# A change to a kernel

A Trainium2 kernel in Tile for eight cores. Each change is traced through the code before it is run; then its result is given, and at the end why.

## The inputs

From the reference program:

~~~python
kernel_name = 'mk_adaln_d1_jaxref_r2_dcf314'
~~~

The reference program's inputs, by name, type and shape, before any split over the cores:

~~~text
L0_attn_x: bfloat16 [2, 4096, 512]
L0_attn_x_r: bfloat16 [1, 1, 512]
L0_attn_x_w: bfloat16 [1, 1, 512]
L0_attn_x_k: bfloat16 [1, 1, 512]
L0_attn_x_v: bfloat16 [1, 1, 512]
L0_attn_x_a: bfloat16 [1, 1, 512]
L0_attn_x_g: bfloat16 [1, 1, 512]
L0_attn_W_r: bfloat16 [512, 512]
L0_attn_W_w: bfloat16 [512, 512]
L0_attn_W_k: bfloat16 [512, 512]
L0_attn_W_v: bfloat16 [512, 512]
L0_attn_W_a: bfloat16 [512, 512]
L0_attn_W_g: bfloat16 [512, 512]
L0_attn_W_out: bfloat16 [512, 512]
L0_attn_b_out: bfloat16 [512]
L0_attn_gn_w: bfloat16 [512]
L0_attn_gn_b: bfloat16 [512]
L0_ffn_W1: bfloat16 [512, 2048]
L0_ffn_b1: bfloat16 [2048]
L0_ffn_W2: bfloat16 [2048, 512]
L0_ffn_b2: bfloat16 [512]
L0_c: bfloat16 [2, 512]
L0_wmod: bfloat16 [512, 3072]
~~~

## The kernel

This version passes the check below. Parts that the changes do not touch are left out, as marked.

~~~python
import ml_dtypes
import numpy as np
import concourse.bass as bass
from concourse import mybir
from concourse.libnrt import ArmIdentity
from concourse.kernels.custom_comms.operand import get_peer_info
BF = mybir.dt.bfloat16
F32 = mybir.dt.float32
ALU = mybir.AluOpType
ACT = mybir.ActivationFunctionType
ENG = mybir.EngineType
GROUPS = [list(range(8))]
ALL = ("core_a", "core_b", "hbm")
LN_EPS = 1e-5
GN_EPS = 0.00064
ORDER = ["w", "k", "a", "v", "r", "g"]
def input_shard_spec():
    spec = {f"L0_attn_W_{j}": (("core_a", "core_b"), None) for j in ORDER}
    spec["L0_attn_W_out"] = (ALL, None)
    spec["L0_wmod"] = (None, ALL)
    return spec
def _tables():
# ... lines 23 to 38 left out
def kernel(tc, ins, outs):
# ... lines 40 to 44 left out
    V, S, G, T, SP = nc.vector, nc.scalar, nc.gpsimd, nc.tensor, nc.sync
# ... lines 46 to 50 left out
    with tc.sbuf_pool(name="per", bufs=1) as per, \
# ... lines 52 to 56 left out
        xt = per.tile([128, 8, 512], BF, name="xt")
        WTo = per.tile([128, 8, 4, 64], BF, name="WTo")
        W1 = per.tile([128, 4, 2048], BF, name="W1")
        W2 = per.tile([128, 16, 512], BF, name="W2")
        cst = per.tile([128, 512], BF, name="cst")
        ident, Cm, Bm, ones = (cst[:, i * 128:(i + 1) * 128] for i in range(4))
        tb = per.tile([128, 101], F32, name="tb")
        vec = per.tile([128, 48], F32, name="vec")
        modc = per.tile([128, 24], F32, name="modc")
        rows = per.tile([128, 2, 512], BF, name="rows")
        epsl = per.tile([128, 3], F32, name="epsl")
        for i, e in enumerate((LN_EPS, GN_EPS, 512 * LN_EPS)):
            V.memset(epsl[:, i:i + 1], e)
        dec = mid.tile([128, 4, 1024], F32, name="dec")
        Pp = mid.tile([128, 4, 1024], BF, name="Pp")
        ak = mid.tile([128, 4, 1024], BF, name="ak")
        rT = mid.tile([128, 4, 1024], BF, name="rT")
        gT = mid.tile([128, 4, 1024], BF, name="gT")
        pay = mid.tile([128, 8], F32, name="pay")
        ev = mid.tile([128, 8, 8], F32, name="ev")
        carry = mid.tile([128, 32], F32, name="carry")
        zero1 = mid.tile([128, 1], F32, name="zero1")
        V.memset(zero1[:], 0.0)
        zeros = zero1[:, 0:1].to_broadcast([128, 512])
        Cc = mid.tile([128, 4, 128], BF, name="Cc")
        Dp = mid.tile([128, 4, 8], F32, name="Dp")
        Ep = mid.tile([128, 4, 8], F32, name="Ep")
        with tc.sbuf_pool(name="early", bufs=1) as early, \
                tc.sbuf_pool(name="rot", bufs=2) as rot:
            WT = [early.tile([128, 8, 4, 128], BF, name=f"WT{j}") for j in range(3)] + [WTo]
            hT = early.tile([128, 4, 1032], BF, name="hT")
            xxT = early.tile([128, 4, 1024], BF, name="xxT")
            c8 = early.tile([8, 128], BF, name="c8")
            vr = early.tile([48, 128], BF, name="vr")
            wm = early.tile([128, 4, 384], BF, name="wm")
            xh = early.tile([1, 512], BF, name="xh")
            wsl = [early.tile([128, 512], BF, name=f"wsl{i}") for i in range(7)]
            def vrow(q, lo, hi, name):
                t = ins[name]
                src = t[:].rearrange("(c p) -> c p", p=128) if len(t.shape) == 1 else \
                    t[:, :, :].rearrange("a b (c p) -> (a b c) p", p=128)
                q.dma_start(out=vr[lo:hi, :], in_=src)
# ... lines 99 to 109 left out
            for n, j in enumerate(ORDER):
                vrow(SP if n % 2 else G, 4 * n, 4 * n + 4, f"L0_attn_x_{j}")
            vrow(G, 24, 28, "L0_attn_gn_w")
            vrow(G, 28, 32, "L0_attn_gn_b")
            vrow(SP, 32, 48, "L0_ffn_b1")
            cc_f = early.tile([128, 8], F32, name="cc_f")
            sg = early.tile([128, 8], F32, name="sg")
            scb = early.tile([128, 2, 4], BF, name="scb")
            mpay = early.tile([128, 6], F32, name="mpay")
            mrec = early.tile([128, 8, 6], F32, name="mrec")
            wpay = [early.tile([128, 4, 128 if j < 3 else 64], BF, name=f"wpay{j}") for j in range(4)]
            idm = early.tile([128, 2, 128], BF, name="idm")
            st = early.tile([128, 9, 6], F32, name="st")
            mv = early.tile([128, 9, 2], F32, name="mv")
            rstd = early.tile([128, 9], F32, name="rstd")
            xnh = early.tile([1, 512], BF, name="xnh")
            hh = early.tile([128, 4], F32, name="hh")
            sa, ca1, sb, cb1 = (modc[:, 4 * i:4 * i + 4] for i in (0, 1, 3, 4))
            mixc = lambda n, c: vec[:, 4 * n + c:4 * n + c + 1]
            def stats(t):
                V.bn_stats(st[:, t, :], xt[:, t, :])
            def aggr(ts):
                for t in ts:
                    V.bn_aggr(mv[:, t, :], st[:, t, :])
            def rstds(lo, hi):
                S.activation(rstd[:, lo:hi], mv[:, lo:hi, 1], ACT.Abs_reciprocal_sqrt, bias=epsl[:, 0:1])
            def normalized(t):
                xn = rot.tile([128, 512], BF, name="xn", bufs=4)
                V.tensor_scalar(out=xn[:], in0=xt[:, t, :], scalar1=mv[:, t, 0:1], scalar2=rstd[:, t:t + 1],
                                op0=ALU.subtract, op1=ALU.mult)
                return xn
            def turned(tps, t, xn):
                for c in range(4):
                    T.transpose(tps[c // 2][:, c % 2, t % 4 * 128:(t % 4 + 1) * 128], xn[:, c * 128:(c + 1) * 128], ident)
            def modulated(hf, tps):
                for c in range(4):
                    S.activation(hT[:, c, 8 + hf * 512:520 + hf * 512], tps[c // 2][:, c % 2, :], ACT.Identity,
                                 scale=ca1[:, c:c + 1], bias=sa[:, c:c + 1])
            def wblock(i):
                tp = pmm.tile([128, 4, 128], F32, name="mm")
                for ic in range(4):
                    for k in range(2):
                        T.matmul(tp[:, ic, :], lhsT=wsl[2 * i + k][:, ic * 128:(ic + 1) * 128], rhs=idm[:, k, :],
                                 start=(k == 0), stop=(k == 1))
                S.activation(wpay[i][:], tp[:], ACT.Copy)
            def lw(n, ic, oc):
                return WT[n // 2][:, 2 * oc + n % 2, ic, :]
            def scaled(n, hf, eng):
                mix = rot.tile([128, 4, 512], BF, name="mix", bufs=6)
                for c in range(4):
                    eng.tensor_scalar(out=mix[:, c, :], in0=xxT[:, c, half(hf)], scalar1=mixc(n, c), scalar2=0.0,
                                      op0=ALU.mult, op1=ALU.add)
                return mix
            def scaling(n, hf):
                mix = rot.tile([128, 4, 512], BF, name="mix", bufs=6)
                def piece(c):
                    S.activation(mix[:, c, :], xxT[:, c, half(hf)], ACT.Identity, scale=mixc(n, c))
                return mix, piece
            def summed(mix, hf, eng):
                hs = slice(8 + hf * 512, 520 + hf * 512)
                if eng is V:
                    V.tensor_tensor(out=mix[:], in0=mix[:], in1=hT[:, :, hs], op=ALU.add)
                else:
                    for c in range(4):
                        eng.tensor_tensor(out=mix[:, c, :], in0=mix[:, c, :], in1=hT[:, c, hs], op=ALU.add)
            def mixed0(hf):
                hs = slice(8 + hf * 512, 520 + hf * 512)
                mix = rot.tile([128, 4, 512], BF, name="mix", bufs=6)
                def diff(c):
                    V.tensor_tensor(out=xxT[:, c, half(hf)], in0=hT[:, c, 7 + hf * 512:519 + hf * 512], in1=hT[:, c, hs],
                                    op=ALU.subtract)
# ... lines 181 to 192 left out
            def product(n, mix, oc):
                ps = pmm.tile([128, 512], F32, name="mm")
                for ic in range(4):
                    T.matmul(ps[:], lhsT=lw(n, ic, oc), rhs=mix[:, ic, :], start=(ic == 0), stop=(ic == 3))
                return ps
            def products(n, mix, done, between=lambda oc: None):
                if n == 0:
                    pss = [pmm.tile([128, 512], F32, name="mm") for _ in range(4)]
                    for c in range(4):
                        for oc in range(4):
                            T.matmul(pss[oc][:], lhsT=lw(n, c, oc), rhs=mix[:, c, :], start=(c == 0), stop=(c == 3))
                    for oc in range(4):
                        done(oc, pss[oc])
                        between(oc)
                    return
                for oc in range(4):
                    done(oc, product(n, mix, oc))
                    between(oc)
            def half(hf):
                return slice(hf * 512, (hf + 1) * 512)
            def w_sig(hf):
                return lambda oc, ps: S.activation(dec[:, oc, half(hf)], ps[:], ACT.Sigmoid, scale=-1.0)
            def w_scan(hf, ocs=range(4)):
                for oc in ocs:
                    V.tensor_tensor_scan(out=Pp[:, oc, half(hf)], data0=dec[:, oc, half(hf)], data1=zeros,
                                         initial=1.0 if hf == 0 else Pp[:, oc, 511:512], op0=ALU.mult, op1=ALU.add)
            def k_tanh(hf):
                return lambda oc, ps: S.activation(ak[:, oc, half(hf)], ps[:], ACT.Tanh)
            al = [rT[:, :, half(hf)] for hf in range(2)]
            def a_sig(hf):
                return lambda oc, ps: S.activation(al[hf][:, oc, :], ps[:], ACT.Sigmoid)
            def a_mult(hf):
                V.tensor_tensor(out=ak[:, :, half(hf)], in0=ak[:, :, half(hf)], in1=al[hf], op=ALU.mult)
            def v_copy(hf):
                return lambda oc, ps: S.activation(al[hf][:, oc, :], ps[:], ACT.Copy)
            def v_scan(hf):
                for oc in range(4):
                    u = rot.tile([128, 512], BF, name="u")
                    V.tensor_tensor(out=u[:], in0=al[hf][:, oc, :], in1=ak[:, oc, half(hf)], op=ALU.mult)
                    V.tensor_tensor_scan(out=ak[:, oc, half(hf)], data0=dec[:, oc, half(hf)], data1=u[:],
                                         initial=0.0 if hf == 0 else ak[:, oc, 511:512], op0=ALU.mult, op1=ALU.add)
            def g_sig(hf):
                return lambda oc, ps: S.activation(gT[:, oc, half(hf)], ps[:], ACT.Sigmoid)
            def r_sig(hf):
                return lambda oc, ps: S.activation(rT[:, oc, half(hf)], ps[:], ACT.Sigmoid)
            def r_mult(hf, ocs):
                q = slice(ocs[0], ocs[-1] + 1)
                V.tensor_tensor(out=ak[:, q, half(hf)], in0=ak[:, q, half(hf)], in1=rT[:, q, half(hf)], op=ALU.mult)
                V.tensor_tensor(out=Pp[:, q, half(hf)], in0=Pp[:, q, half(hf)], in1=rT[:, q, half(hf)], op=ALU.mult)
            sgn = early.tile([128, 2, 4], F32, name="sgn")
            mag = early.tile([128, 2, 4], F32, name="mag")
            dg = gT[:, 0, :].rearrange("p (q n) -> p q n", q=8)
            gab = early.tile([128, 512], BF, name="gab")
            bo = early.tile([128, 512], BF, name="bo")
            b2 = early.tile([128, 512], BF, name="b2")
            gbb2 = per.tile([128, 512], F32, name="gbb2")
            def gate_columns():
                for k, i in ((0, 2), (1, 5)):
                    V.tensor_scalar(out=sgn[:, k, :], in0=modc[:, 4 * i:4 * i + 4], scalar1=0.0, scalar2=2.0,
                                    op0=ALU.is_ge, op1=ALU.mult)
                    V.scalar_tensor_tensor(out=mag[:, k, :], in0=modc[:, 4 * i:4 * i + 4], scalar=-1.0,
                                           in1=modc[:, 4 * i:4 * i + 4], op0=ALU.mult, op1=ALU.max)
                V.tensor_scalar(out=modc[:, 16:20], in0=modc[:, 16:20], scalar1=512 ** 0.5, scalar2=None, op0=ALU.mult)
                V.tensor_scalar(out=mag[:], in0=mag[:], scalar1=0.25, scalar2=None, op0=ALU.max)
                V.scalar_tensor_tensor(out=mag[:].rearrange("p k c -> p (k c)"), in0=sgn[:].rearrange("p k c -> p (k c)"),
                                       scalar=-1.0, in1=mag[:].rearrange("p k c -> p (k c)"), op0=ALU.add, op1=ALU.mult)
            def gate_diagonals():
                for q in range(8):
                    G.tensor_scalar(out=dg[:, q, :], in0=ident, scalar1=mag[:, q // 4, q % 4:q % 4 + 1], scalar2=0.0,
                                    op0=ALU.mult, op1=ALU.add)
            def gate_rows():
                for k in range(2):
                    pr = pgn.tile([128, 512], F32, name="cen")
                    T.matmul(pr[:], lhsT=ones, rhs=dg[:, 4 * k:4 * k + 4, :].rearrange("p c n -> p (c n)"), start=True, stop=True)
                    S.activation(rows[:, k, :], pr[:], ACT.Copy)
            def gated_bias():
                G.tensor_tensor(out=gab[:], in0=rows[:, 0, :], in1=bo[:], op=ALU.mult)
            def gated_x(ts):
                for t in ts:
                    G.tensor_tensor(out=xt[:, t, :], in0=xt[:, t, :], in1=gab[:], op=ALU.add)
            def bank(pool):
                return pool.tile([128, 512], F32, name="cen" if pool is pgn else "tp" if pool is ptp else "mm")
            def gn_front(hf, c, pool):
                sl = half(hf)
                cen = bank(pool)
                T.matmul(cen[:], lhsT=Cm, rhs=ak[:, c, sl], start=True, stop=False)
                T.matmul(cen[:], lhsT=Cc[:, c, :], rhs=Pp[:, c, sl], start=False, stop=True)
                sq = gnp.tile([128, 512], BF, name="sq", bufs=3)
                S.activation(sq[:], cen[:], ACT.Square)
                wcen = gnp.tile([128, 512], BF, name="wcen", bufs=4)
                V.tensor_scalar(out=wcen[:], in0=cen[:], scalar1=vec[:, 24 + c:25 + c], scalar2=None, op0=ALU.mult)
                return wcen, sq
            def gn_var(f, pool):
                var = bank(pool)
                T.matmul(var[:], lhsT=Bm, rhs=f[1][:], start=True, stop=True)
                return var
            def gn_rstd(var):
                rs = gnp.tile([128, 512], BF, name="rs", bufs=3)
                S.activation(rs[:], var[:], ACT.Abs_reciprocal_sqrt, bias=epsl[:, 1:2])
                return rs
            def gn_gate(hf, c, f, rs):
                wcen = f[0]
                V.tensor_tensor(out=wcen[:], in0=wcen[:], in1=rs[:], op=ALU.mult)
                V.scalar_tensor_tensor(out=gT[:, c, half(hf)], in0=wcen[:], scalar=vec[:, 28 + c:29 + c],
                                       in1=gT[:, c, half(hf)], op0=ALU.add, op1=ALU.mult)
            x1s = [dec[:, 2 * hf:2 * hf + 2, :].rearrange("p a (b f) -> p (a b) f", f=512) for hf in range(2)]
            h2s = [rT[:, :, half(hf)] for hf in range(2)]
            sms = [per.tile([128, 4], F32, name=f"sm{hf}") for hf in range(2)]
            vss = [per.tile([128, 4], F32, name=f"vs{hf}") for hf in range(2)]
            def out_mm(t, pool):
                ps = bank(pool)
                for ic in range(4):
                    T.matmul(ps[:], lhsT=gT[:, ic, t * 128:(t + 1) * 128], rhs=WTo[:, :, ic, :],
                             start=(ic == 0), stop=(ic == 3))
                return ps
            def out_x1(t, ps):
                hf, tq = t // 4, t % 4
                x1, sm, vs = x1s[hf], sms[hf], vss[hf]
                V.scalar_tensor_tensor(out=x1[:, tq, :], in0=ps[:], scalar=1.0, in1=xt[:, t, :], op0=ALU.mult, op1=ALU.add,
                                       accum_out=sm[:, tq:tq + 1])
                V.tensor_scalar(out=sm[:, tq:tq + 1], in0=sm[:, tq:tq + 1], scalar1=-1.0 / 512, scalar2=None, op0=ALU.mult)
                junk = gnp.tile([128, 512], BF, name="sq", bufs=3)
                S.activation(junk[:], x1[:, tq, :], ACT.Square, bias=sm[:, tq:tq + 1], accum_out=vs[:, tq:tq + 1])
                S.activation(vs[:, tq:tq + 1], vs[:, tq:tq + 1], ACT.Abs_reciprocal_sqrt, bias=epsl[:, 2:3])
            def out_xn(t):
                hf, tq = t // 4, t % 4
                xn = gnp.tile([128, 512], BF, name="tt", bufs=4)
                V.tensor_scalar(out=xn[:], in0=x1s[hf][:, tq, :], scalar1=sms[hf][:, tq:tq + 1], scalar2=vss[hf][:, tq:tq + 1],
                                op0=ALU.add, op1=ALU.mult)
                return xn
            def out_turn(tps, t, xn):
                for c in range(4):
                    T.transpose(tps[c // 2][:, c % 2, (t % 4) * 128:(t % 4 + 1) * 128], xn[:, c * 128:(c + 1) * 128], ident)
            def out_h2(hf, tps):
                for c in range(4):
                    if c % 2 == 0:
                        S.activation(h2s[hf][:, c, :], tps[c // 2][:, c % 2, :], ACT.Identity,
                                     scale=cb1[:, c:c + 1], bias=sb[:, c:c + 1])
                    else:
                        V.tensor_scalar(out=h2s[hf][:, c, :], in0=tps[c // 2][:, c % 2, :], scalar1=cb1[:, c:c + 1],
                                        scalar2=sb[:, c:c + 1], op0=ALU.mult, op1=ALU.add)
            with tc.collective(replica_groups=GROUPS, shared_outs=[mrec[:], ev[:]] + [w[:] for w in WT], sems=6) as cc:
                def send_w(j):
                    inc = cc.remote_dma_broadcast_einops(
                        WT[j][:].rearrange("p r i f -> p r (i f)"), wpay[j][:].rearrange("p i f -> p (i f)"),
                        remote_sem=cc.sems[1 + j], repeat="R p f -> S p R f")
                    cc.wait_inc(cc.sems[1 + j], inc, acquire=[WT[j][:]])
                with tc.manual_schedule(engines={ENG.PE, ENG.DVE, ENG.Activation, ENG.Pool}):
                    V.memset(mv[:], 1.0)
                    pc = pgn.tile([128, 8], BF, name="cen")
                    T.transpose(pc[:], c8[:], ident[0:8, 0:8])
                    V.tensor_copy(cc_f[:], pc[:])
                    S.activation(sg[:], cc_f[:], ACT.Sigmoid)
                    S.activation(rstd[:, 8:9], epsl[:, 0:1], ACT.Abs_reciprocal_sqrt)
                    stats(0)
                    V.tensor_tensor(out=scb[:].rearrange("p b c -> p (b c)"), in0=sg[:], in1=cc_f[:], op=ALU.mult)
# ... lines 349 to 354 left out
                    pm = pgn.tile([128, 6], F32, name="cen")
# ... lines 356 to 375 left out
                    SP.dma_start(out=bo[:], in_=ins["L0_attn_b_out"][:].partition_broadcast(128))
                    SP.dma_start(out=b2[:], in_=ins["L0_ffn_b2"][:].partition_broadcast(128))
                    x1 = normalized(1)
                    S.activation(gab[0:1, :], xh[:], ACT.Copy, scale=-1.0 / 512, accum_out=mv[0:1, 8, 0:1])
                    S.activation(gab[0:1, :], xh[:], ACT.Square, bias=mv[0:1, 8, 0:1], accum_out=mv[0:1, 8, 1:2])
                    S.activation(rstd[0:1, 8:9], mv[0:1, 8, 1:2], ACT.Abs_reciprocal_sqrt, scale=1.0 / 512, bias=epsl[0:1, 0:1])
                    stats(2)
                    stats(3)
                    aggr(range(2, 4))
                    rstds(2, 4)
                    pv = pgn.tile([128, 48], BF, name="cen")
                    T.transpose(pv[:], vr[:], ident[0:48, 0:48])
                    V.tensor_scalar(out=xnh[:], in0=xh[:], scalar1=mv[0:1, 8, 0:1], scalar2=rstd[0:1, 8:9],
                                    op0=ALU.add, op1=ALU.mult)
                    x2 = normalized(2)
                    x3 = normalized(3)
                    mr = mrec[:].rearrange("p r (j b) -> p (r j) b", b=2)
                    V.tensor_scalar(out=modc[:], in0=mr[:, :, 0], scalar1=tb[:, 97:98], scalar2=None, op0=ALU.mult)
                    V.scalar_tensor_tensor(out=modc[:], in0=mr[:, :, 1], scalar=tb[:, 98:99], in1=modc[:],
                                           op0=ALU.mult, op1=ALU.add)
                    for i in (1, 4):
                        V.tensor_scalar(out=modc[:, 4 * i:4 * i + 4], in0=modc[:, 4 * i:4 * i + 4], scalar1=1.0,
                                        scalar2=None, op0=ALU.add)
                    V.tensor_copy(vec[:], pv[:])
                    ta = [ptp.tile([128, 2, 512], BF, name="tp") for _ in range(2)]
                    turned(ta, 0, x0)
                    turned(ta, 1, x1)
                    ph = pgn.tile([128, 4, 2], BF, name="cen")
                    for c in range(4):
                        T.transpose(ph[:, c, 0:1], xnh[:, c * 128:(c + 1) * 128], ident[0:1, 0:1])
                    turned(ta, 2, x2)
                    turned(ta, 3, x3)
                    modulated(0, ta)
                    V.tensor_tensor(out=hh[:], in0=ph[:, :, 0], in1=ca1, op=ALU.mult)
                    V.tensor_tensor(out=hh[:], in0=hh[:], in1=sa, op=ALU.add)
                    V.tensor_scalar(out=hT[:, :, 7], in0=hh[:], scalar1=tb[:, 0:1], scalar2=None, op0=ALU.mult)
                    wa = mixed0(0)
                    ka = scaled(1, 0, G)
                    wblock(1)
                    send_w(1)
                    a0 = scaled(2, 0, G)
                    summed(ka, 0, V)
                    products(0, wa, w_sig(0))
                    for t in (4, 5, 6, 7):
                        stats(t)
# ... lines 421 to 427 left out
                    tb1 = [ptp.tile([128, 2, 512], BF, name="tp") for _ in range(2)]
# ... lines 429 to 436 left out
                    tp = pgn.tile([128, 4, 64], BF, name="cen")
# ... lines 438 to 445 left out
                    SP.dma_start(out=W1[:], in_=ins["L0_ffn_W1"][:, :].rearrange("(ic p) n -> p ic n", p=128))
                    SP.dma_start(out=W2[:], in_=ins["L0_ffn_W2"][:, :].rearrange("(kc p) n -> p kc n", p=128))
                    kb = scaled(1, 1, V)
                    summed(kb, 1, V)
                    a1 = scaled(2, 1, G)
                    send_w(3)
                    summed(v0, 0, G)
                    r0, piece = scaling(4, 0)
                    products(1, kb, k_tanh(1), piece)
                    w_scan(0, range(2, 4))
                    summed(a1, 1, V)
                    gate_rows()
                    summed(r0, 0, G)
                    w_scan(1)
                    v1, piece = scaling(3, 1)
                    products(2, a1, a_sig(1), piece)
                    a_mult(0)
                    summed(v1, 1, G)
                    g0, piece = scaling(5, 0)
                    products(3, v0, v_copy(0), piece)
                    a_mult(1)
                    summed(g0, 0, G)
                    gated_bias()
                    r1, piece = scaling(4, 1)
                    products(3, v1, v_copy(1), piece)
                    v_scan(0)
                    summed(r1, 1, G)
                    g1, piece = scaling(5, 1)
                    products(4, r0, r_sig(0), piece)
                    v_scan(1)
                    V.tensor_copy(pay[:, 0:4], ak[:, :, 1023])
                    V.tensor_copy(pay[:, 4:8], Pp[:, :, 1023])
                    inc = cc.remote_dma_broadcast_einops(ev[:], pay[:], remote_sem=cc.sems[5], repeat="R p f -> S p R f")
                    cc.wait_inc(cc.sems[5], inc, acquire=[ev[:]])
                    summed(g1, 1, G)
                    for ic in range(4):
                        G.tensor_tensor(out=WTo[:, :, ic, :], in0=WTo[:, :, ic, :],
                                        in1=rows[:, 0, :].rearrange("p (r f) -> p r f", r=8), op=ALU.mult)
                    gated_x(range(8))
                    r_mult(0, range(0, 2))
                    evr = ev[:].rearrange("p r f -> p f r")
                    m3 = lambda o: tb[:, o:o + 32].rearrange("p (c r) -> p c r", c=4)
                    V.tensor_tensor(out=Dp[:], in0=evr[:, 4:8, :], in1=m3(1), op=ALU.mult)
                    V.tensor_tensor(out=Ep[:], in0=evr[:, 0:4, :], in1=m3(65), op=ALU.mult)
                    V.tensor_tensor(out=Dp[:], in0=Dp[:], in1=m3(33), op=ALU.add)
                    V.tensor_tensor_scan(out=carry[:], data0=Dp[:].rearrange("p c r -> p (c r)"),
                                         data1=Ep[:].rearrange("p c r -> p (c r)"), initial=0.0, op0=ALU.mult, op1=ALU.add)
                    for c in range(4):
                        V.tensor_scalar(out=Cc[:, c, :], in0=Cm, scalar1=carry[:, c * 8 + 7:c * 8 + 8], scalar2=None, op0=ALU.mult)
                    r_mult(0, range(2, 4))
                    fa = []
                    def fronts(oc):
                        if oc >= 2:
                            for c in (2 * oc - 4, 2 * oc - 3):
                                fa.append(gn_front(0, c, pgn if oc == 2 else ptp))
                    products(5, g0, g_sig(0), fronts)
                    va = [gn_var(fa[c], pgn) for c in range(2)]
                    pr = [product(4, r1, 0)]
                    va += [gn_var(fa[c], ptp) for c in range(2, 4)]
                    sa_ = [gn_rstd(v) for v in va]
                    pr += [product(4, r1, oc) for oc in range(1, 4)]
                    for oc in range(4):
                        r_sig(1)(oc, pr[oc])
                    for c in range(4):
                        gn_gate(0, c, fa[c], sa_[c])
                    products(5, g1, g_sig(1))
                    r_mult(1, range(0, 2))
                    r_mult(1, range(2, 4))
                    o = [out_mm(t, pmm) for t in range(4)]
                    fb, xa = [], []
                    out_x1(0, o[0])
                    out_x1(1, o[1])
                    out_x1(2, o[2])
                    xa.append(out_xn(0))
                    out_x1(3, o[3])
                    fb.append(gn_front(1, 0, pgn))
                    fb.append(gn_front(1, 1, pgn))
                    xa.append(out_xn(1))
                    xa.append(out_xn(2))
                    tps = [ptp.tile([128, 2, 512], BF, name="tp") for _ in range(2)]
                    out_turn(tps, 0, xa[0])
                    out_turn(tps, 1, xa[1])
                    xa.append(out_xn(3))
                    fb.append(gn_front(1, 2, pmm))
                    out_turn(tps, 2, xa[2])
                    fb.append(gn_front(1, 3, pmm))
                    vb = [gn_var(fb[c], pgn) for c in range(2)]
                    out_turn(tps, 3, xa[3])
                    out_h2(0, tps)
                    sb_ = [gn_rstd(v) for v in vb]
                    G.tensor_tensor(out=gbb2[:], in0=rows[:, 1, :], in1=b2[:], op=ALU.mult)
                    for kc in range(16):
                        G.tensor_tensor(out=W2[:, kc, :], in0=W2[:, kc, :], in1=rows[:, 1, :], op=ALU.mult)
        with tc.sbuf_pool(name="late", bufs=1, reuse_waits="tile") as late:
            land = [late.tile([128, 7, 512 if t < 7 else 256], BF, name=f"land{t}") for t in range(9)]
            def hidden(hf, hook=None):
                h1 = []
                for kc in range(16):
                    ps = pmm.tile([128, 512], F32, name="mm")
                    for ic in range(4):
                        T.matmul(ps[:], lhsT=W1[:, ic, kc * 128:(kc + 1) * 128], rhs=h2s[hf][:, ic, :],
                                 start=(ic == 0), stop=(ic == 3))
                    h = late.tile([128, 512], BF, name="h1", bufs=18)
                    if kc % 2 == 0:
                        S.activation(h[:], ps[:], ACT.Relu, bias=vec[:, 32 + kc:33 + kc])
                    else:
                        V.tensor_scalar(out=h[:], in0=ps[:], scalar1=vec[:, 32 + kc:33 + kc], scalar2=0.0,
                                        op0=ALU.add, op1=ALU.max)
                    h1.append(h)
                    if hook is not None:
                        hook(kc)
                for tq in range(4):
                    G.tensor_tensor(out=x1s[hf][:, tq, :], in0=x1s[hf][:, tq, :], in1=gbb2[:], op=ALU.add)
                return h1
            def contract(hf, h1, cc):
                x1 = x1s[hf]
                for tq in range(4):
                    t = hf * 4 + tq
                    for n0, n1, sem in ((0, 512, t),) if t < 7 else ((0, 256, 7), (256, 512, 8)):
                        ps = pmm.tile([128, 512], F32, name="mm")
                        for kc in range(16):
                            T.matmul(ps[:, 0:n1 - n0], lhsT=h1[kc][:, tq * 128:(tq + 1) * 128], rhs=W2[:, kc, n0:n1],
                                     start=(kc == 0), stop=(kc == 15))
                        y = gnp.tile([128, n1 - n0], BF, name=f"y{n1 - n0}")
                        V.tensor_tensor(out=y[:], in0=ps[:, 0:n1 - n0], in1=x1[:, tq, n0:n1], op=ALU.add)
                        for arm in tc.SwitchCoreId([ENG.Pool, ENG.SP], n=128):
                            r = arm.logical % 8
                            if r == 0:
                                SP.dma_start(out=outr[t][:, 0, n0:n1], in_=y[:])
                                if t == 0:
                                    cc.wait_entry_barrier(synchronizes=[l[:] for l in land])
                                cc.wait_inc(cc.sems[sem], 80, acquire=[land[sem][:]])
                                SP.dma_start(out=outr[t][:, 1:8, n0:n1], in_=land[sem][:])
                            else:
                                peer = get_peer_info(arm.pa, place[arm.logical - r])
                                cc.remote_dma(land[sem][:, r - 1, :], y[:], remote_sem=cc.sems[sem], pid=peer.peer_pid,
                                              routing_id=peer.peer_routing_id, dma_engine_mask=peer.peer_dma_mask)
            ob, nb = {}, []
            def second_half(kc):
                if kc == 1:
                    vb.extend(gn_var(fb[c], pgn) for c in range(2, 4))
                    sb_.extend(gn_rstd(v) for v in vb[2:])
                elif 2 <= kc < 6:
                    gn_gate(1, kc - 2, fb[kc - 2], sb_[kc - 2])
                if 6 <= kc < 10:
                    ob[kc - 2] = out_mm(kc - 2, pgn)
                if 7 <= kc < 11:
                    out_x1(kc - 3, ob[kc - 3])
                if kc == 12:
                    nb.extend(out_xn(t) for t in range(4, 8))
                if kc == 14:
                    tps = [ptp.tile([128, 2, 512], BF, name="tp") for _ in range(2)]
                    for t in range(4):
                        out_turn(tps, t, nb[t])
                    out_h2(1, tps)
            with tc.manual_schedule(engines={ENG.PE, ENG.Activation, ENG.DVE}):
                ha = hidden(0, second_half)
            with tc.collective(replica_groups=GROUPS, shared_outs=[l[:] for l in land], sems=9) as cc:
                contract(0, ha, cc)
                hb = hidden(1)
                contract(1, hb, cc)
~~~

## The check

Each version is built for the chip and then run in the instruction-level simulator with its race detector on. The run must end, and the outputs must be finite and agree with the reference within bounds. A version can fail by a data race, a semaphore race, a deadlock, NaN or inf, wrong values, a read of memory that it has not written, or a refusal by the build. The simulator fills memory that was never written with NaN and refuses most reads of bytes that still belong to an earlier tile. Tile gives a tile its slot at its first write; tiles of one tag take their slots in the order in which the code first writes them, while other ready work may be reordered; a deadlock over slots is found when the kernel is built.

## Change 1, to the kernel above

~~~diff
--- before.py
+++ after.py
@@ -122,7 +122,6 @@
             st = early.tile([128, 9, 6], F32, name="st")
             mv = early.tile([128, 9, 2], F32, name="mv")
             rstd = early.tile([128, 9], F32, name="rstd")
-            xnh = early.tile([1, 512], BF, name="xnh")
             hh = early.tile([128, 4], F32, name="hh")
             sa, ca1, sb, cb1 = (modc[:, 4 * i:4 * i + 4] for i in (0, 1, 3, 4))
             mixc = lambda n, c: vec[:, 4 * n + c:4 * n + c + 1]
@@ -226,10 +225,16 @@
             def v_copy(hf):
                 return lambda oc, ps: S.activation(al[hf][:, oc, :], ps[:], ACT.Copy)
             def v_scan(hf):
-                for oc in range(4):
+                us = []
+                def product_of(oc):
                     u = rot.tile([128, 512], BF, name="u")
                     V.tensor_tensor(out=u[:], in0=al[hf][:, oc, :], in1=ak[:, oc, half(hf)], op=ALU.mult)
-                    V.tensor_tensor_scan(out=ak[:, oc, half(hf)], data0=dec[:, oc, half(hf)], data1=u[:],
+                    us.append(u)
+                product_of(0)
+                for oc in range(4):
+                    if oc < 3:
+                        product_of(oc + 1)
+                    V.tensor_tensor_scan(out=ak[:, oc, half(hf)], data0=dec[:, oc, half(hf)], data1=us[oc][:],
                                          initial=0.0 if hf == 0 else ak[:, oc, 511:512], op0=ALU.mult, op1=ALU.add)
             def g_sig(hf):
                 return lambda oc, ps: S.activation(gT[:, oc, half(hf)], ps[:], ACT.Sigmoid)
@@ -277,11 +282,13 @@
                 cen = bank(pool)
                 T.matmul(cen[:], lhsT=Cm, rhs=ak[:, c, sl], start=True, stop=False)
                 T.matmul(cen[:], lhsT=Cc[:, c, :], rhs=Pp[:, c, sl], start=False, stop=True)
-                sq = gnp.tile([128, 512], BF, name="sq", bufs=3)
+                sq = gnp.tile([128, 512], BF, name="sq", bufs=4)
                 S.activation(sq[:], cen[:], ACT.Square)
                 wcen = gnp.tile([128, 512], BF, name="wcen", bufs=4)
+                return wcen, sq, cen, c
+            def gn_weigh(f):
+                wcen, _, cen, c = f
                 V.tensor_scalar(out=wcen[:], in0=cen[:], scalar1=vec[:, 24 + c:25 + c], scalar2=None, op0=ALU.mult)
-                return wcen, sq
             def gn_var(f, pool):
                 var = bank(pool)
                 T.matmul(var[:], lhsT=Bm, rhs=f[1][:], start=True, stop=True)
@@ -305,31 +312,33 @@
                     T.matmul(ps[:], lhsT=gT[:, ic, t * 128:(t + 1) * 128], rhs=WTo[:, :, ic, :],
                              start=(ic == 0), stop=(ic == 3))
                 return ps
+            xns = {}
             def out_x1(t, ps):
                 hf, tq = t // 4, t % 4
                 x1, sm, vs = x1s[hf], sms[hf], vss[hf]
                 V.scalar_tensor_tensor(out=x1[:, tq, :], in0=ps[:], scalar=1.0, in1=xt[:, t, :], op0=ALU.mult, op1=ALU.add,
                                        accum_out=sm[:, tq:tq + 1])
                 V.tensor_scalar(out=sm[:, tq:tq + 1], in0=sm[:, tq:tq + 1], scalar1=-1.0 / 512, scalar2=None, op0=ALU.mult)
-                junk = gnp.tile([128, 512], BF, name="sq", bufs=3)
-                S.activation(junk[:], x1[:, tq, :], ACT.Square, bias=sm[:, tq:tq + 1], accum_out=vs[:, tq:tq + 1])
+                xn = gnp.tile([128, 512], BF, name="tt", bufs=4)
+                xns[t] = xn
+                S.activation(xn[:], x1[:, tq, :], ACT.Square, bias=sm[:, tq:tq + 1], accum_out=vs[:, tq:tq + 1])
                 S.activation(vs[:, tq:tq + 1], vs[:, tq:tq + 1], ACT.Abs_reciprocal_sqrt, bias=epsl[:, 2:3])
             def out_xn(t):
                 hf, tq = t // 4, t % 4
-                xn = gnp.tile([128, 512], BF, name="tt", bufs=4)
+                xn = xns.pop(t)
                 V.tensor_scalar(out=xn[:], in0=x1s[hf][:, tq, :], scalar1=sms[hf][:, tq:tq + 1], scalar2=vss[hf][:, tq:tq + 1],
                                 op0=ALU.add, op1=ALU.mult)
                 return xn
             def out_turn(tps, t, xn):
                 for c in range(4):
                     T.transpose(tps[c // 2][:, c % 2, (t % 4) * 128:(t % 4 + 1) * 128], xn[:, c * 128:(c + 1) * 128], ident)
-            def out_h2(hf, tps):
+            def out_h2(hf, tps, cols=slice(0, 512)):
                 for c in range(4):
                     if c % 2 == 0:
-                        S.activation(h2s[hf][:, c, :], tps[c // 2][:, c % 2, :], ACT.Identity,
+                        S.activation(h2s[hf][:, c, cols], tps[c // 2][:, c % 2, cols], ACT.Identity,
                                      scale=cb1[:, c:c + 1], bias=sb[:, c:c + 1])
                     else:
-                        V.tensor_scalar(out=h2s[hf][:, c, :], in0=tps[c // 2][:, c % 2, :], scalar1=cb1[:, c:c + 1],
+                        V.tensor_scalar(out=h2s[hf][:, c, cols], in0=tps[c // 2][:, c % 2, cols], scalar1=cb1[:, c:c + 1],
                                         scalar2=sb[:, c:c + 1], op0=ALU.mult, op1=ALU.add)
             with tc.collective(replica_groups=GROUPS, shared_outs=[mrec[:], ev[:]] + [w[:] for w in WT], sems=6) as cc:
                 def send_w(j):
@@ -385,7 +394,7 @@
                     rstds(2, 4)
                     pv = pgn.tile([128, 48], BF, name="cen")
                     T.transpose(pv[:], vr[:], ident[0:48, 0:48])
-                    V.tensor_scalar(out=xnh[:], in0=xh[:], scalar1=mv[0:1, 8, 0:1], scalar2=rstd[0:1, 8:9],
+                    V.tensor_scalar(out=xh[:], in0=xh[:], scalar1=mv[0:1, 8, 0:1], scalar2=rstd[0:1, 8:9],
                                     op0=ALU.add, op1=ALU.mult)
                     x2 = normalized(2)
                     x3 = normalized(3)
@@ -402,7 +411,7 @@
                     turned(ta, 1, x1)
                     ph = pgn.tile([128, 4, 2], BF, name="cen")
                     for c in range(4):
-                        T.transpose(ph[:, c, 0:1], xnh[:, c * 128:(c + 1) * 128], ident[0:1, 0:1])
+                        T.transpose(ph[:, c, 0:1], xh[:, c * 128:(c + 1) * 128], ident[0:1, 0:1])
                     turned(ta, 2, x2)
                     turned(ta, 3, x3)
                     modulated(0, ta)
@@ -457,12 +466,12 @@
                     gate_rows()
                     summed(r0, 0, G)
                     w_scan(1)
-                    v1, piece = scaling(3, 1)
-                    products(2, a1, a_sig(1), piece)
+                    v1 = scaled(3, 1, V)
+                    products(2, a1, a_sig(1))
                     a_mult(0)
                     summed(v1, 1, G)
-                    g0, piece = scaling(5, 0)
-                    products(3, v0, v_copy(0), piece)
+                    g0 = scaled(5, 0, V)
+                    products(3, v0, v_copy(0))
                     a_mult(1)
                     summed(g0, 0, G)
                     gated_bias()
@@ -482,6 +491,9 @@
                         G.tensor_tensor(out=WTo[:, :, ic, :], in0=WTo[:, :, ic, :],
                                         in1=rows[:, 0, :].rearrange("p (r f) -> p r f", r=8), op=ALU.mult)
                     gated_x(range(8))
+                    G.tensor_tensor(out=gbb2[:], in0=rows[:, 1, :], in1=b2[:], op=ALU.mult)
+                    for kc in range(16):
+                        G.tensor_tensor(out=W2[:, kc, :], in0=W2[:, kc, :], in1=rows[:, 1, :], op=ALU.mult)
                     r_mult(0, range(0, 2))
                     evr = ev[:].rearrange("p r f -> p f r")
                     m3 = lambda o: tb[:, o:o + 32].rearrange("p (c r) -> p c r", c=4)
@@ -493,69 +505,51 @@
                     for c in range(4):
                         V.tensor_scalar(out=Cc[:, c, :], in0=Cm, scalar1=carry[:, c * 8 + 7:c * 8 + 8], scalar2=None, op0=ALU.mult)
                     r_mult(0, range(2, 4))
-                    fa = []
-                    def fronts(oc):
-                        if oc >= 2:
-                            for c in (2 * oc - 4, 2 * oc - 3):
-                                fa.append(gn_front(0, c, pgn if oc == 2 else ptp))
-                    products(5, g0, g_sig(0), fronts)
+                    products(5, g0, g_sig(0))
+                    fa = [gn_front(0, c, pgn) for c in range(2)]
+                    for f in fa:
+                        gn_weigh(f)
+                    pr = [product(4, r1, 0)]
+                    r_sig(1)(0, pr[0])
+                    fa += [gn_front(0, c, ptp) for c in range(2, 4)]
+                    for f in fa[2:]:
+                        gn_weigh(f)
                     va = [gn_var(fa[c], pgn) for c in range(2)]
-                    pr = [product(4, r1, 0)]
+                    pr.append(product(4, r1, 1))
                     va += [gn_var(fa[c], ptp) for c in range(2, 4)]
-                    sa_ = [gn_rstd(v) for v in va]
-                    pr += [product(4, r1, oc) for oc in range(1, 4)]
-                    for oc in range(4):
+                    ra = [gn_rstd(v) for v in va]
+                    pr += [product(4, r1, oc) for oc in range(2, 4)]
+                    for oc in range(1, 4):
                         r_sig(1)(oc, pr[oc])
                     for c in range(4):
-                        gn_gate(0, c, fa[c], sa_[c])
+                        gn_gate(0, c, fa[c], ra[c])
                     products(5, g1, g_sig(1))
                     r_mult(1, range(0, 2))
                     r_mult(1, range(2, 4))
-                    o = [out_mm(t, pmm) for t in range(4)]
-                    fb, xa = [], []
-                    out_x1(0, o[0])
-                    out_x1(1, o[1])
-                    out_x1(2, o[2])
-                    xa.append(out_xn(0))
-                    out_x1(3, o[3])
-                    fb.append(gn_front(1, 0, pgn))
-                    fb.append(gn_front(1, 1, pgn))
-                    xa.append(out_xn(1))
-                    xa.append(out_xn(2))
-                    tps = [ptp.tile([128, 2, 512], BF, name="tp") for _ in range(2)]
-                    out_turn(tps, 0, xa[0])
-                    out_turn(tps, 1, xa[1])
-                    xa.append(out_xn(3))
-                    fb.append(gn_front(1, 2, pmm))
-                    out_turn(tps, 2, xa[2])
-                    fb.append(gn_front(1, 3, pmm))
-                    vb = [gn_var(fb[c], pgn) for c in range(2)]
-                    out_turn(tps, 3, xa[3])
-                    out_h2(0, tps)
-                    sb_ = [gn_rstd(v) for v in vb]
-                    G.tensor_tensor(out=gbb2[:], in0=rows[:, 1, :], in1=b2[:], op=ALU.mult)
-                    for kc in range(16):
-                        G.tensor_tensor(out=W2[:, kc, :], in0=W2[:, kc, :], in1=rows[:, 1, :], op=ALU.mult)
         with tc.sbuf_pool(name="late", bufs=1, reuse_waits="tile") as late:
             land = [late.tile([128, 7, 512 if t < 7 else 256], BF, name=f"land{t}") for t in range(9)]
-            def hidden(hf, hook=None):
+            def neurons(hf, kc, ps, cols=slice(0, 512)):
+                for ic in range(4):
+                    T.matmul(ps[:, cols], lhsT=W1[:, ic, kc * 128:(kc + 1) * 128], rhs=h2s[hf][:, ic, cols],
+                             start=(ic == 0), stop=(ic == 3))
+            def rectified(kc, ps, on_act):
+                h = late.tile([128, 512], BF, name="h1", bufs=18)
+                if on_act:
+                    S.activation(h[:], ps[:], ACT.Relu, bias=vec[:, 32 + kc:33 + kc])
+                else:
+                    V.tensor_scalar(out=h[:], in0=ps[:], scalar1=vec[:, 32 + kc:33 + kc], scalar2=0.0,
+                                    op0=ALU.add, op1=ALU.max)
+                return h
+            def biased(hf):
+                for tq in range(4):
+                    G.tensor_tensor(out=x1s[hf][:, tq, :], in0=x1s[hf][:, tq, :], in1=gbb2[:], op=ALU.add)
+            def hidden(hf):
                 h1 = []
                 for kc in range(16):
-                    ps = pmm.tile([128, 512], F32, name="mm")
-                    for ic in range(4):
-                        T.matmul(ps[:], lhsT=W1[:, ic, kc * 128:(kc + 1) * 128], rhs=h2s[hf][:, ic, :],
-                                 start=(ic == 0), stop=(ic == 3))
-                    h = late.tile([128, 512], BF, name="h1", bufs=18)
-                    if kc % 2 == 0:
-                        S.activation(h[:], ps[:], ACT.Relu, bias=vec[:, 32 + kc:33 + kc])
-                    else:
-                        V.tensor_scalar(out=h[:], in0=ps[:], scalar1=vec[:, 32 + kc:33 + kc], scalar2=0.0,
-                                        op0=ALU.add, op1=ALU.max)
-                    h1.append(h)
-                    if hook is not None:
-                        hook(kc)
-                for tq in range(4):
-                    G.tensor_tensor(out=x1s[hf][:, tq, :], in0=x1s[hf][:, tq, :], in1=gbb2[:], op=ALU.add)
+                    ps = bank(pmm)
+                    neurons(hf, kc, ps)
+                    h1.append(rectified(kc, ps, kc % 2 == 0))
+                biased(hf)
                 return h1
             def contract(hf, h1, cc):
                 x1 = x1s[hf]
@@ -580,26 +574,62 @@
                                 peer = get_peer_info(arm.pa, place[arm.logical - r])
                                 cc.remote_dma(land[sem][:, r - 1, :], y[:], remote_sem=cc.sems[sem], pid=peer.peer_pid,
                                               routing_id=peer.peer_routing_id, dma_engine_mask=peer.peer_dma_mask)
-            ob, nb = {}, []
-            def second_half(kc):
-                if kc == 1:
-                    vb.extend(gn_var(fb[c], pgn) for c in range(2, 4))
-                    sb_.extend(gn_rstd(v) for v in vb[2:])
-                elif 2 <= kc < 6:
-                    gn_gate(1, kc - 2, fb[kc - 2], sb_[kc - 2])
-                if 6 <= kc < 10:
-                    ob[kc - 2] = out_mm(kc - 2, pgn)
-                if 7 <= kc < 11:
-                    out_x1(kc - 3, ob[kc - 3])
-                if kc == 12:
-                    nb.extend(out_xn(t) for t in range(4, 8))
-                if kc == 14:
-                    tps = [ptp.tile([128, 2, 512], BF, name="tp") for _ in range(2)]
-                    for t in range(4):
-                        out_turn(tps, t, nb[t])
-                    out_h2(1, tps)
             with tc.manual_schedule(engines={ENG.PE, ENG.Activation, ENG.DVE}):
-                ha = hidden(0, second_half)
+                lo, hi = slice(0, 256), slice(256, 512)
+                o = [out_mm(t, pmm) for t in range(4)]
+                out_x1(0, o[0])
+                out_x1(1, o[1])
+                xn0 = out_xn(0)
+                out_x1(2, o[2])
+                xn1 = out_xn(1)
+                out_x1(3, o[3])
+                fb = [gn_front(1, c, pgn) for c in range(2)]
+                xn2 = out_xn(2)
+                tps = [ptp.tile([128, 2, 512], BF, name="tp") for _ in range(2)]
+                out_turn(tps, 0, xn0)
+                out_turn(tps, 1, xn1)
+                out_h2(0, tps, lo)
+                xn3 = out_xn(3)
+                fb += [gn_front(1, c, pmm) for c in range(2, 4)]
+                pk = [bank(pmm) for _ in range(2)]
+                for kc in range(2):
+                    neurons(0, kc, pk[kc], lo)
+                out_turn(tps, 2, xn2)
+                out_turn(tps, 3, xn3)
+                for f in fb[2:]:
+                    gn_weigh(f)
+                out_h2(0, tps, hi)
+                for f in fb[:2]:
+                    gn_weigh(f)
+                pk += [bank(pmm) for _ in range(2)]
+                for kc in range(2, 4):
+                    neurons(0, kc, pk[kc], lo)
+                vb = [gn_var(fb[c], pgn) for c in range(2)]
+                rb = [gn_rstd(v) for v in vb]
+                ha = []
+                for kc in range(4):
+                    neurons(0, kc, pk[kc], hi)
+                    ha.append(rectified(kc, pk[kc], True))
+                vb += [gn_var(fb[c], pgn) for c in range(2, 4)]
+                rb += [gn_rstd(v) for v in vb[2:]]
+                ob, nb = {}, []
+                for kc in range(4, 16):
+                    ps = bank(pmm)
+                    neurons(0, kc, ps)
+                    ha.append(rectified(kc, ps, kc < 9 or kc % 2 == 0))
+                    if kc < 8:
+                        gn_gate(1, kc - 4, fb[kc - 4], rb[kc - 4])
+                    if 9 <= kc < 13:
+                        ob[kc - 5] = out_mm(kc - 5, pgn)
+                    if 10 <= kc < 14:
+                        out_x1(kc - 6, ob[kc - 6])
+                    if kc >= 14:
+                        nb.extend(out_xn(t) for t in range(2 * kc - 24, 2 * kc - 22))
+                tps = [ptp.tile([128, 2, 512], BF, name="tp") for _ in range(2)]
+                for t in range(4):
+                    out_turn(tps, t, nb[t])
+                out_h2(1, tps)
+            biased(0)
             with tc.collective(replica_groups=GROUPS, shared_outs=[l[:] for l in land], sems=9) as cc:
                 contract(0, ha, cc)
                 hb = hidden(1)
~~~

### Trace

1. Hunks in order.
- `xnh` goes (early pool, 1024 B per partition).
- `v_scan`: the product for oc+1 is issued ahead of the scan for oc; tag `u`, 2 slots from `rot`.
- `gn_front`: `sq` bufs 3→4, the V weighting split off into `gn_weigh`, and the tuple becomes (wcen, sq, cen, c).
- `out_x1`: the Square's junk goes into the `tt` tile that `out_xn` later fills, kept in `xns`; `out_h2` gains `cols`.
- `xh` is normalised in place and transposed.
- `v1`, `g0`: `scaled(..., V)` instead of ACT pieces (tag `mix`, 6 slots).
- `gbb2` and the W2 scaling move earlier on Pool.
- Half-0 group norm is reordered (tags `cen`, `tp`, `mm`, `rs`); the half-0 output part leaves the first collective.
- `neurons`, `rectified`, `biased` replace the body of `hidden`; the late schedule is rewritten with column halves.

2. Space. `sq` adds 1024 B to `gnp`, which is used both beside `early` and beside `late`. Removing `xnh` takes 1024 B from `early`. The peak beside `early` is therefore level to the byte. Beside `late`: land is 7·7168 + 2·3584 = 57344 B, plus h1 18·1024 = 18432, so 75776 B. `early` plus `rot` has WT 24576, hT 8256, xxT 8192, wsl 7168 and mix 24576 alone, 72768 B, and xn, u, wm, wpay, gab, bo, b2 add about 16 KB. `late` is not the peak, so 1 KiB more in `gnp` fits.

3. `xh` in place. `S.activation(gab[0:1, :], xh[:], ACT.Copy...)` and the Square read `xh`; V then writes `xh` from `xh`, `mv` and `rstd`. Is an ACT reader still open? It is a write after read on one tile, which gets a wait, and the scalars come from those ACT results anyway. The only printed later reader is the transpose, which wants the normalised row. Input and output overlap exactly, element on element.

4. `v_scan` by hand. Product 0 takes u slot 0, product 1 slot 1, scan 0 reads slot 0. At oc=1 product 2 needs slot 0, whose last reader, scan 0, precedes it on V. At oc=2 product 3 follows scan 1; at oc=3 only scan 3 remains. Does a product read a scanned `ak`? Product oc+1 reads column oc+1, which only scan oc+1 overwrites, later. For hf=1 the initial value is `ak[:, oc, 511:512]` from half 0. The same-engine hazards go through tracked tiles.

5. `v1` and `g0` on V. Lines 421-445 are partly left out, so the exact mix ordinal is unseen. Can V wait on a mix slot that only later V work frees? At `v1`'s first write the tiles with future consumers are v0, a1 and r0; wa, ka, a0 and kb have their products issued earlier, assuming those left-out ones are. With v1 that is four, then g0 is five. Freeing kb needs `products(1, kb, ...)`, whose V input `summed(kb, 1, V)` is earlier on V. a1's `summed(a1, 1, V)` is earlier as well. Neither release waits on a V instruction behind the blocked one, so no cycle shows. `G` sums follow the new V writes through tile tracking.

6. Pool moves. `gbb2` reads `rows[:, 1, :]` (from `gate_rows`) and `b2` (DMA); W2 was loaded by `SP.dma_start(out=W2[:]...)`. All writers come earlier, and `b2` is now read while `early` is certainly open. Operands are SBUF, as the Trainium skill requires of GpSimd, which cannot touch PSUM. `contract` is the only W2 reader.

7. Half-0 group norm slots. The banks appear to be cen 2, tp 2, mm 4. fa0, fa1 take both cen; both are squared and weighed before `va` 0,1 want the slots. fa2, fa3 take both tp and are weighed before va 2,3. pr[0..3] take the four mm after g0's evacuations. `rs` has 3 slots and four `gn_rstd` come in a row: does the fourth hang ACT? It waits for `gn_gate(0, 0)` on V, which needs wcen 0, rs 0 and gT half 0, all issued to ACT before the fourth. V advances and frees the slot. `r_sig(1)(0, pr[0])` overwrites rT half 1, whose reader `v_scan(1)` is well before it on V.

8. Code moved into `late`. `out_mm` reads gT and WTo; `out_x1` writes a view of dec and reads xt; `gn_front` reads ak, Pp, Cc. None is an early tile. The first collective's waits on WT and ev remain printed ahead of the move. h1 may sit on early bytes; `late` keeps `reuse_waits="tile"`.

9. The `tt` tile. ACT Square writes xn, then V `out_xn` writes it again after reading `vss`, which ACT wrote later still. Could a transpose read squares? `out_turn` follows `out_xn` in the code on the same tile. Tiles 0..3 fill four slots; tile 4 first writes at kc=10, after the four `out_turn(tps, 0..3)` on PE. `xns.pop` finds each t: 0..3, then 4,5 at kc=14 (2·14−24=4) and 6,7 at kc=15.

10. Late mm slots. o[0..3] fill four; `out_x1` 0..3 free them. fb2, fb3, pk[0], pk[1] then fill four. pk[2] and pk[3] need fb2 and fb3 released: Square on ACT and `for f in fb[2:]: gn_weigh(f)` on V, placed before. V order there is x1(3), xn2, h2 lo, xn3, weigh 2, weigh 3, h2 hi, weigh 0, weigh 1. xn3 needs nothing from PE beyond o[3]; h2 hi needs out_turn 3 on PE, which stands before neurons 2. No circle.

11. Half-bank groups. `neurons(0, 0, pk[0], lo)` opens and closes a group in columns 0:256; later `hi` starts in 256:512 of the same bank. Does its start destroy lo? The Trainium skill says `first_mm` clears the bits over the bank and not the data, and lo is already complete (ic==3), never added to again. `rectified` reads `ps[:]` after both. h2 lo covers columns from t=0,1, which are exactly turned before `out_h2(0, tps, lo)`; turns 2, 3 write other columns of that bank, and Tile's bank tracking orders the readers against PE.

12. cen and rs in the late part. fb0, fb1 hold cen until weighed; vb0, vb1 follow. vb2, vb3 reuse them after rb0, rb1. The fourth rs, rb3, waits for `gn_gate(1, 0)`, next on V after weigh 1, whose multiply by rs needs only rb0 and wcen 0. ACT's rectified(4) stands behind rb3, but the gate does not need it. wcen first writes run fb2, fb3, fb0, fb1 into four slots freed by half 0's gates.

13. kc loop. kc=4..7: gates 0..3. ob[4] at kc=9, ob[5] at 10 fill cen; out_x1(4) at 10 frees for ob[6] at 11; out_x1(5) at 11 for ob[7] at 12; out_x1(7) at 13. gT half 1 is gated in full at kc=7. ha receives 4 + 12 = 16 tiles within 18. The second tps pair follows h2 hi. `biased(0)` runs after all `out_xn` of half 0 and before `contract(0, ...)`.

14. Weighing. Every slot wait found is met by work not behind the waiter. The riskiest new access is the split group in pk[0..3], closed by the bit-only clearing and by lo being finished; the next is xn holding junk, closed by `out_xn` writing the whole tile before any transpose. The unseen lines leave the mix order and the bank counts open. The forecast is that the version passes.

Verdict before the run: it passes the check (chance of passing: 87 in 100).

### Result

The version passed the check.

## Why change 1 passed

A near version deadlocked:

~~~text
concourse.bass_interp.DeadlockException: Deadlock detected!
Tile sq_1049 (needed by I-1050, InstActivation from kernel.py::287) is waiting for a slot of tag 'sq' (without tag= or offset=, a tile's tag is its name) of pool 'gnp' (bufs=3); all of that tag's slots are held by sq_1013, sq_1019, sq_1043.
Tile mm_1079 (needed by I-1084, InstMatmult from kernel.py::532) is waiting for a slot of tag 'mm' (without tag= or offset=, a tile's tag is its name) of pool 'pmm' (bufs=4); all of that tag's slots are held by mm_1046, mm_1052, mm_1053, mm_1078.
If the tiles on a line above must be live at the same time, raise bufs= for their tag or give some of them another tag.
[cut]
~~~

From that version to this one (the hunks that bear on the fault; 5 others are left out):

~~~diff
--- before.py
+++ after.py
@@ -284,5 +283,5 @@
                 T.matmul(cen[:], lhsT=Cm, rhs=ak[:, c, sl], start=True, stop=False)
                 T.matmul(cen[:], lhsT=Cc[:, c, :], rhs=Pp[:, c, sl], start=False, stop=True)
-                sq = gnp.tile([128, 512], BF, name="sq", bufs=3)
+                sq = gnp.tile([128, 512], BF, name="sq", bufs=4)
                 S.activation(sq[:], cen[:], ACT.Square)
                 wcen = gnp.tile([128, 512], BF, name="wcen", bufs=4)
~~~

The tightest place is the late block, where PE issues all four half-1 fronts before any `gn_var(fb[c], pgn)`. Each front's Square holds an `sq` tile until its `gn_var` matmul reads it, so four live together. The line that keeps it right is `sq = gnp.tile([128, 512], BF, name="sq", bufs=4)`.

With `bufs=3` the near version stopped there. The message names tiles by name and number, not by front or list element. By the hunk's line numbers `kernel.py::287` is the Square of `gn_front`, and counting the tiles and instructions of the printed block one by one from I-1050 gives `pk[3]` as `mm_1079` and its first matmul as I-1084. By that order they are these. `sq_1013`, `sq_1019`, `sq_1043` are fronts 0, 1, 2, and `sq_1049` is front 3. Front 3's Square therefore cannot run, and its PSUM tile `mm_1046` stays held. `mm_1052`, `mm_1053`, `mm_1078` are `pk[0]`, `pk[1]`, `pk[2]`; `pk[3]` (`mm_1079`) finds no bank. PE waits at `neurons(0, 3, pk[3], lo)`, ahead of the `gn_var` that would free `sq_1013`.

The rule, from the message and the code: a tag needs as many slots as tiles held before its first releasing reader, where that reader stands behind work that waits for the last of those tiles. Half 0 also has four fronts, but nothing that waits for front 3's bank stands on PE before `gn_var(fa[0], pgn)`, which frees the first slot.

Moving junk to `tt` does not by itself break the circle: with three slots the four fronts still collide (not run). Dropping `xnh` saves the 1024 B that the fourth slot costs.

On a chip. No chip run of this version is shown, and a pass in the simulator leaves that open.

The trace in hindsight. The forecast was right, but the deciding count is missing. Step 10 came nearest: it made `pk[2]` and `pk[3]` depend on "Square on ACT" without asking whether the Square has an `sq` slot. Step 12 counted `cen`, `rs` and `wcen`, not `sq`.

Step 5, "then g0 is five": by its own criterion a1 drops out, its products being issued before g0's first write; v0, r0, v1, g0 make four. Step 6, "`contract` is the only W2 reader": the moved Pool multiply reads W2 as `in0` too. Step 7, "all issued to ACT before the fourth": wcen 0 is written by V in `gn_weigh`, not by ACT; that write is earlier on V than the gate, so the conclusion stands.

Step 5 rests on left-out lines, and step 7's `cen` and `tp` bank counts are a guess; the message confirms `mm` at four. The pass settles, for the simulator, the split-bank and `mix` doubts.

To carry over. When a reordering issues several producers before their first releasing reader, count the live tiles of every tag each producer writes, scratch tiles such as `sq` included, against `bufs`, and check what the releasing engine waits for before that reader.
